# A change to a kernel

A Trainium2 kernel in raw Bass. Each change is traced through the code before it is run; then its result is given, and at the end why.

## The inputs

From the reference program:

~~~python
kernel_name = 'mk_decoder_postln_d1_seqx_r8_9dc3cb'
~~~

The reference program's inputs, by name, type and shape:

~~~text
x: float32 [4, 256, 256]
ctx_1024: float32 [4, 256, 128]
L0_attn_Wq: float32 [256, 256]
L0_attn_Wk: float32 [256, 256]
L0_attn_Wv: float32 [256, 256]
L0_attn_Wo: float32 [256, 256]
L0_xattn_in_proj_w: float32 [256, 128]
L0_xattn_conv_w: float32 [256, 4]
L0_xattn_conv_b: float32 [256]
L0_xattn_x_proj_w: float32 [40, 256]
L0_xattn_dt_proj_w: float32 [256, 8]
L0_xattn_dt_proj_b: float32 [256]
L0_xattn_A_log: float32 [256, 16]
L0_xattn_D: float32 [256]
L0_ffn_w_router: float32 [256, 8]
L0_ffn_w_gate: float32 [8, 256, 512]
L0_ffn_w_up: float32 [8, 256, 512]
L0_ffn_w_down: float32 [8, 512, 256]
~~~

## The kernel

This version passes the check below. Parts that the changes do not touch are left out, as marked.

~~~python
from contextlib import ExitStack
import concourse.bass as bass
from concourse import mybir
F32 = mybir.dt.float32
F32R = mybir.dt.float32r
BF16 = mybir.dt.bfloat16
U32 = mybir.dt.uint32
I32 = mybir.dt.int32
ALU = mybir.AluOpType
ACT = mybir.ActivationFunctionType
AX_X = mybir.AxisListType.X
P = 128
# ... lines 13 to 16 left out
BANK = 512
class Chain:
    def __init__(self, engine, semaphore):
        self.engine, self.semaphore, self.base, self.n = engine, semaphore, 0, 0
# ... lines 21 to 56 left out
):
    B, S, HID = x.shape
    DM = ctx_in.shape[2]
    DI, DC = conv_w.shape
    DS = A_log.shape[1]
# ... lines 62 to 68 left out
    T = B * S
    HALVES = DI // P
# ... lines 71 to 73 left out
    BC = 2 * DS
    NP = DS // 2
    STEPS = B * NP
    TH = T // BANK
    BH = B // TH
    GROUPS = 4
# ... lines 80 to 89 left out
    with ExitStack() as stack:
        def sb(name, shape, dt=F32):
            return stack.enter_context(nc.sbuf_tensor(name, shape, dt))
        def sem(name):
            return stack.enter_context(nc.semaphore(name))
# ... lines 95 to 99 left out
        ident = sb("ident", [P, P])
# ... lines 101 to 120 left out
        delta = sb("delta", [P, B, HALVES, S])
        du = sb("du", [P, B, HALVES, S])
        u_sb = sb("u_sb", [P, B, HALVES, S])
# ... lines 124 to 156 left out
        dA, at = carve(area, 0, DA, 2, HALVES, S)
        states, at = carve(area, at, ST, 2, HALVES, S)
        xT, at = carve(area, at, FC, S)
        hT, at = carve(area, at, FC, S)
        assert at <= area.shape[1]
        early = experts[:, 0:EARLY].rearrange("p e n -> p (e n)")
        c_ctx, at = carve(early, 0, NT, DM)
        ctxT, at = carve(early, at, T)
        win_raw, at = carve(early, at, HALVES, DM)
        winT, at = carve(early, at, DI)
        xp_raw, at = carve(early, at, DI)
        xpT, at = carve(early, at, HALVES, 3 * BC + DR)
        dtw_raw, at = carve(early, at, HALVES, DR + 1)
        dtwT, at = carve(early, at, DI)
        dt_lo, at = carve(early, at, T)
        e_abs, at = carve(early, at, TH, HALVES, BANK)
        e_fix, at = carve(early, at, TH, HALVES, BANK)
        e_log, at = carve(early, at, TH, HALVES, BANK)
        bc_r, at = carve(early, at, T)
        bc_half, at = carve(early, at, T)
# ... lines 177 to 180 left out
        u_flat = u_sb[:].rearrange("p b h s -> p (b h s)")
        wT_flat = wT[:].rearrange("p i k n -> p (i k n)")
        XG, YG = 3, 3
        x_rows, at = carve(delta_flat, 0, XG, HID)
        xgT, at = carve(delta_flat, at, 2, FC, P)
        y_rows, at = carve(delta_flat, at, YG, HID)
        assert at <= delta_flat.shape[1]
        silu_g, at = carve(du_flat, 0, 2, INTER)
        h_f, at = carve(du_flat, at, 2, INTER)
        assert at <= du_flat.shape[1]
        hgT, at = carve(u_flat, 0, 2, IC, P)
        in_tile, at = carve(u_flat, at, PICKS * P // 2)
# ... lines 193 to 196 left out
        small, at = carve(wT_flat, 0, 3, NT)
        probs, at = carve(wT_flat, at, NT, NE)
        top_val, at = carve(wT_flat, at, NT, 8)
        top_idx_f, at = carve(wT_flat, at, NT, 8)
        picked, at = carve(wT_flat, at, TOPK, NT, NE)
        picked_rank, at = carve(wT_flat, at, TOPK, NT, NE)
        rank, at = carve(wT_flat, at, PICKS)
        base_of, at = carve(wT_flat, at, PICKS)
        over, at = carve(wT_flat, at, PICKS, NE - 1)
        tile_of, at = carve(wT_flat, at, PICKS)
        place, at = carve(wT_flat, at, PICKS)
        slot, at = carve(wT_flat, at, PICKS)
        n_over, at = carve(wT_flat, at, NE, NE)
        tiles_of, at = carve(wT_flat, at, NE)
        ends, at = carve(wT_flat, at, NE)
        begins, at = carve(wT_flat, at, NE)
        reached, at = carve(wT_flat, at, SLOTS, NE)
        slot_e, at = carve(wT_flat, at, SLOTS)
        row_f, at = carve(wT_flat, at, SLOTS)
        plane, at = carve(wT_flat, at, SLOTS)
        assert at <= 3 * FC * HID
        bf_flat = o_sb[:].rearrange("p q n -> p (q n)").bitcast(BF16)
        picks_b, at = carve(bf_flat, 0, NT + 1, NE)
        marks, at = carve(bf_flat, at, 2, PICKS, SLOTS)
        assert at <= bf_flat.shape[1]
        w_diag = probT[:].rearrange("p j h n -> p (j h) n")
        in_slot, at = carve(x_in[:, 0].rearrange("p q n -> p (q n)"), 0, PICKS, SLOTS)
        psS = stack.enter_context(nc.psum_tensor("psS", [P, 4, BANK], F32))
        psD = stack.enter_context(nc.psum_tensor("psD", [P, 2, BANK], F32))
        psB, psY = psD[:, 0, :], psD[:, 1, :]
        psT = stack.enter_context(nc.psum_tensor("psT", [P, BANK], F32))
        psO = stack.enter_context(nc.psum_tensor("psO", [P, BANK], F32))
        def halves(view):
            return view.rearrange("p (h s) -> p h s", h=HALVES)
        def y_bank(s):
            return (psO if s % 2 else psY)[:, 0:HID]
        def by_tensor(g):
            return g % NP == NP - 1 and g < STEPS - NP
        def sums(g):
            return sum(not by_tensor(i) for i in range(g))
        def input_bank(i):
# ... lines 238 to 243 stand in the diff
            return rows32_b[:, r:r + 1].broadcast_to([3 * BC, P])
        def two(bank):
            return bank.rearrange("p (k n) -> p k n", k=2)
        def z_plane(i):
            return z_out[SPARE + i * T:SPARE + (i + 1) * T, :].rearrange("(t p) n -> p t n", p=P)
        def head_of(G, r):
            g = G % GROUPS
# ... lines 251 to 257 stand in the diff
                 "shifted lexp_rdy picks_rdy rank_ps in_slot_rdy in_tile_rdy marks_act marks_pool rows_ps rows_rdy "
                 "slots_rdy xgT_ps xgT_rdy gate_ps up_ps silu_rdy h_rdy hgT_ps hgT_rdy down_ps y_rdy diag_rdy z_sum final_rdy last_rdy "
# ... lines 260 to 266 stand in the diff
         shifted, lexp_rdy, picks_rdy, rank_ps, in_slot_rdy, in_tile_rdy, marks_act, marks_pool, rows_ps, rows_rdy,
         slots_rdy, xgT_ps, xgT_rdy, gate_ps, up_ps, silu_rdy, h_rdy, hgT_ps, hgT_rdy, down_ps, y_rdy, diag_rdy, z_sum, final_rdy, last_rdy,
         dve_chain, pool_chain, act_chain) = (sem(n) for n in names)
        ld_ctx = [sem(f"ld_ctx{i}") for i in range(TH)]
# ... lines 271 to 276 left out
        taken = {}
        order = []
        for b in range(B + 1):
            f = b - 1
            if b < B:
                order += [("prob", 3 * GROUPS * b + i) for i in range(3 * 2)]
            if f >= 0:
                order += [("gated", f)]
            if b < B:
                order += [("prob", 3 * GROUPS * b + i) for i in range(3 * 2, 3 * 4)]
            if f >= 0:
                order += [("x2T", f), ("logit", f)]
            if b < B:
                order += [("oT", b)]
        for i, use in enumerate(order):
            taken[use] = i + 1
        @block.sync
        def _(sp):
            for th in range(TH):
                sp.dma_start(c_ctx[:, 4 * th:4 * th + 4], ctx_in.rearrange("b (q p) d -> p (b q) d", p=P)[
                    :, 4 * th:4 * th + 4]).then_inc(ld_ctx[th], 16)
            sp.dma_start(xp_raw[0:DR + BC, :], x_proj_w).then_inc(ld_ssm, 16)
            sp.dma_start(dtw_raw[:, :, 0:DR], dt_proj_w.rearrange("(h p) r -> p h r", p=P)).then_inc(ld_ssm, 16)
            with nc.allow_non_contiguous_dma(reason="256 values, one to a partition"):
                sp.dma_start(dtw_raw[:, :, DR:DR + 1], dt_proj_b.rearrange("(h p o) -> p h o", p=P, o=1)).then_inc(ld_ssm, 16)
            for i, w in ((2, Wv), (3, Wo)):
                sp.dma_start(w_raw[:, i], w.rearrange("(c p) n -> p c n", p=P)).then_inc(ld_attn, 16)
            def load_x(b):
                if b >= 2:
                    sp.wait_ge(res_rdy, b - 1)
                sp.dma_start(x_in[:, b % 2], x[b].rearrange("(q p) d -> p q d", p=P)).then_inc(ld_x[b % 2], 16)
            load_x(0)
            with nc.allow_non_contiguous_dma(reason="256 values, one to a partition"):
                sp.dma_start(vec_sb[:, 1, :], D_skip.rearrange("(h p) -> p h", p=P)).then_inc(ld_small, 16)
            sp.dma_start(A_sb[:], A_log.rearrange("(h p) n -> p h n", p=P)).then_inc(ld_small, 16)
            sp.dma_start(wr_sb[:], w_router.rearrange("(k p) e -> p k e", p=P)).then_inc(ld_small, 16)
            load_x(1)
            def store_c(th):
                cols = slice(th * BANK, (th + 1) * BANK)
                sp.wait_ge(half_rdy, th + 1)
                sp.dma_start(c_dram[:, cols], bc_half[DS:2 * DS, cols]).then_inc(c_stored, 16)
                sp.wait_ge(c_stored, 16 * (th + 1))
            def load_c(g):
                b, m = divmod(g, NP)
                if g >= CR:
                    sp.wait_ge(hC_rdy, g - CR + 1)
                rows = c_dram[2 * m:2 * m + 2, b * S:(b + 1) * S].rearrange("(o n) s -> o n s", o=1)
                sp.dma_start(c_rows[:, g % CR], rows.broadcast_to([P, 2, S])).then_inc(ld_c[g % CR], 16)
            def load_expert(e):
                for i, w in enumerate((w_gate, w_up)):
                    sp.dma_start(gate_up_of(slice(e, e + 1), i),
                                 w[e].rearrange("(k p) n -> p k n", p=P)).then_inc(ld_expert, 16)
                sp.dma_start(down_of(slice(e, e + 1)),
                             w_down[e].rearrange("(k p) n -> p k n", p=P)).then_inc(ld_expert, 16)
            def keep_x2(b):
                sp.wait_ge(x2_rdy, b + 1)
                sp.dma_start(x2_rows[:].rearrange("(t p) n -> p t n", p=P)[:, 2 * b:2 * b + QC, :],
# ... lines 334 to 337 left out
            store_c(1)
            for b in range(B):
                for m in range(NP):
                    if NP * b + m + CR < STEPS:
# ... lines 342 to 350 stand in the diff
                    load_x(b + 2)
            sp.wait_ge(scanned, 2 * STEPS)
            load_expert(EARLY)
            sp.wait_ge(attn_ps, B)
            sp.wait_ge(y_sum, sums(STEPS - 2))
            load_expert(NE - 1)
            sp.wait_ge(y_sum, sums(STEPS))
# ... lines 358 to 360 left out
            for i in range(YG):
                sp.wait_ge(z_stored[i], 16 * len(range(i, SLOTS, YG)))
            for t in range(NT // QC):
                sp.dma_start(z_rows[0][:, 2 * t:2 * t + 2, :], z_plane(0)[:, 2 * t:2 * t + 2, :]).then_inc(ld_z[t], 16)
            for t in range(NT):
                if t == NT - 2:
                    sp.wait_ge(last_rdy, 1)
                else:
                    sp.wait_ge(final_rdy, min(t + 1, NT - 1))
                sp.dma_start(
                    out.rearrange("b (q p) d -> p (b q) d", p=P)[:, t, :], x_sb[:, t, :]
                ).then_inc(stored, 16)
            sp.wait_ge(stored, 16 * NT)
        @block.gpsimd
        def _(pool):
            chain = Chain(pool, pool_chain)
            link = chain.link
            link(pool.memset(ident[:], 0.0))
            pool.affine_select(out=ident[:], in_=ident[:], compare_op=ALU.not_equal, fill=1.0, base=0,
# ... lines 380 to 383 left out
            link(pool.tensor_copy(ident_b[:], ident[:]))
            link(pool.memset(mask_qk[:], 0.0))
            pool.affine_select(out=mask_qk[:], in_=mask_qk[:], compare_op=ALU.is_ge, fill=MASKED, base=0,
                               pattern=[[-1, P]], channel_multiplier=1).then_inc(mask_rdy, 1)
            pool.wait_ge(mask_rdy, 1)
# ... lines 389 to 391 left out
            pool.memset(v_sb[:, :, :, HD:HD + 1].rearrange("p q h d -> p (q h) d"), 1.0).then_inc(ones_rdy, 1)
            def split_bc(th):
                cols = slice(th * BANK, (th + 1) * BANK)
                mid, low = slice(BC, 2 * BC), slice(2 * BC, 3 * BC)
                pool.wait_ge(bc_rest_rdy, th + 1)
                link(pool.tensor_copy(bc_parts[mid, cols], bc_r[mid, cols]))
                link(pool.tensor_copy(bc_parts[low, cols], bc_r[low, cols]))
                pool.tensor_tensor(bc_parts[low, cols], bc_r[low, cols], bc_parts[low, cols],
                                   ALU.subtract).then_inc(bc_rdy, 1)
                pool.wait_ge(bc_rdy, th + 1)
            def fix_log(b):
                th = b // BH
                pool.wait_ge(exp_rdy, th + 1)
                fix, e = of_batch(e_fix, b), of_batch(e_abs, b)
                link(pool.tensor_scalar(fix, e, 1.0, -1.0, ALU.add, ALU.add))
                link(pool.tensor_tensor(fix, fix, e, ALU.subtract))
                pool.wait_ge(relu_rdy, HALVES * (th + 1))
# ... lines 409 to 417 stand in the diff
                    pool.wait_ge(done, count)
                pool.wait_ge(var_rdy, k + 1)
                pool.tensor_scalar(shift[:, n], mv[:, n, :, 0], -1.0, None, ALU.mult)
                link(pool.tensor_scalar(rstd[:, n], mv[:, n, :, 1], LN_EPS, None, ALU.add))
                link(pool.tensor_tensor(rstd[:, n], rstd[:, n], exponent[:], ALU.pow))
                pool.tensor_tensor(shift[:, n], shift[:, n], rstd[:, n], ALU.mult).then_inc(rstd_rdy, 1)
# ... lines 424 to 427 left out
            def multiply_c(g):
                pool.wait_ge(ld_c[g % CR], 16 * (g // CR + 1))
                pool.wait_ge(scanned, 2 * g + 2)
                pool.tensor_tensor(states[:, g % ST], states[:, g % ST], c_rows[:, g % CR].rearrange(
                    "p n (o s) -> p n o s", o=1).broadcast_to([P, 2, HALVES, S]), ALU.mult).then_inc(hC_rdy, 1)
                pool.wait_ge(hC_rdy, g + 1)
                b, m = divmod(g, NP)
                if m == NP - 1:
# ... lines 436 to 440 left out
                pool.wait_ge(pair_rdy, sums(g) + 1)
                if m == 0:
                    pool.wait_ge(skip_rdy, HALVES * (b + 1))
                else:
                    pool.wait_ge(y_sum, sums(g))
                pool.tensor_tensor(y_sb[:, b % 2], y_sb[:, b % 2], states[:, g % ST, 0], ALU.add).then_inc(y_sum, 1)
            def gate_output(b):
                pool.wait_ge(folded, b + 1)
                pool.wait_ge(gx_rdy, b + 1)
                pool.tensor_tensor(y_sb[:, b % 2], y_sb[:, b % 2], gx[:, b % 2], ALU.mult).then_inc(gated_rdy, 1)
            link(pool.memset(exponent[:], -0.5))
            for b in range(B):
                for m in range(NP):
                    if NP * b + m < STEPS - 1:
# ... lines 455 to 460 stand in the diff
                        inverse_deviation(2 * b, 0, x1_rdy, b)
                    elif m == 1 and b == 0:
                        link(pool.memset(lower[:], 1.0))
                        link(pool.affine_select(out=lower[:], in_=lower[:], compare_op=ALU.is_gt, fill=0.0, base=0,
# ... lines 465 to 467 left out
                    elif m == 2 and b == 0:
# ... lines 469 to 479 left out
            pool.tensor_tensor(marks[:, 1], in_slot, iota_row[:, SLOTS:SLOTS + PICKS].rearrange(
                "p (k o) -> p k o", o=1).broadcast_to([P, PICKS, SLOTS]), ALU.mult).then_inc(marks_pool, 1)
# ... lines 482 to 507 left out
        def _(act):
# ... lines 509 to 515 left out
            act.activation(recip[:, 0, 0:1], ident[:, 0:1], ACT.Silu)
            for th in range(TH):
# ... lines 518 to 536 left out
            def take_wT(i):
                act.wait_ge(wT_ps, i + 1)
                act.copy(wT[:, i], two(psS[:, i, :])).then_inc(wT_rdy, 1)
            def take_first_xT():
                act.wait_ge(xT_ps, 1)
                act.copy(xT, two(psO[:])).then_inc(xT_rdy, 1)
            def magnitude(th):
                act.wait_ge(delta_ps, HALVES * (th + 1))
                act.activation(e_abs[:, th], psS[:, HALVES * th:HALVES * (th + 1), :], ACT.Abs).then_inc(abs_rdy, 1)
            def exponential(th):
                act.wait_ge(abs_rdy, th + 1)
                act.activation(e_abs[:, th], e_abs[:, th], ACT.Exp, scale=-1.0).then_inc(exp_rdy, 1)
            def logarithm(th):
                act.wait_ge(exp_rdy, th + 1)
                act.activation(e_log[:, th], e_abs[:, th], ACT.Ln, bias=1.0).then_inc(log_rdy, 1)
# ... lines 552 to 567 left out
            act.activation(A_sb[:], A_sb[:], ACT.Exp).then_inc(A_rdy, 1)
            act.wait_ge(A_rdy, 1)
            act.mul(A_sb[:], A_sb[:], -1.0).then_inc(A_rdy, 1)
            act.wait_ge(A_rdy, 2)
# ... lines 572 to 601 left out
            def take_v(b):
                act.wait_ge(v_ps, b + 1)
                bank = two(psS[:, 3, :])
                for q in range(QC):
                    ins = act.copy(v_sb[:, q, :, 0:HD], bank[:, q].rearrange("p (h d) -> p h d", d=HD))
                ins.then_inc(v_rdy, 1)
# ... lines 608 to 615 left out
            def take_probT(G, j):
# ... lines 617 to 619 left out
                act.copy(probT[:, j], psT[:].rearrange("p (h n) -> p h n", h=GH)).then_inc(psT_taken, 1)
            def take_o(G):
                act.wait_ge(pv_ps, G + 1)
                act.copy(oT_sb[:], psO[:, 0:S]).then_inc(o_rdy, 1)
            def take_oT(b):
                act.wait_ge(oT_ps, b + 1)
                act.copy(hT, two(psT[:])).then_inc(psT_taken, 1)
# ... lines 627 to 638 left out
            def take_x2T(b):
                act.wait_ge(x2T_ps, b + 1)
                act.copy(x2T[:], two(psT[:])).then_inc(psT_taken, 1)
            act.wait_ge(du_rdy, 1)
            decay(0)
            for b in range(B):
                f = b - 1
                for m in range(NP):
                    g = NP * b + m
                    if 0 < g < STEPS - 2:
                        if (g + 2) % NP == 0:
                            act.wait_ge(du_rdy, (g + 2) // NP + 1)
# ... lines 651 to 659 left out
                    if g == 0:
                        decay(1)
                        act.wait_ge(D_rdy, 1)
# ... lines 663 to 693 left out
            def take_rows(s):
# ... lines 695 to 697 left out
                act.copy(xgT[:, s % 2], psT[:, 0:FC * P].rearrange("p (k n) -> p k n", k=FC)).then_inc(xgT_rdy, 1)
# ... lines 699 to 736 left out
        def _(dve):
# ... lines 738 to 740 left out
            link(dve.tensor_tensor(rows32[:], ident[0:3 * BC, 0:BC], ident[0:3 * BC, BC:2 * BC], ALU.add))
            link(dve.tensor_tensor(rows32[:], rows32[:], ident[0:3 * BC, 2 * BC:3 * BC], ALU.add))
            dve.tensor_copy(rows32_b[:], rows32[:]).then_inc(pick_rdy, 1)
            link(dve.tensor_reduce(hsum[:], ident[:].rearrange("p (c n) -> p c n", n=HD), AX_X, ALU.add))
            link(dve.tensor_reduce(hmask[:], hsum[:].rearrange("p (g a) -> p a g", a=2), AX_X, ALU.add))
            dve.tensor_scalar(hmask[:], hmask[:], SCALE, None, ALU.mult).then_inc(pick_rdy, 1)
            dve.wait_ge(winT_ps, 1)
            dve.tensor_copy(winT, psO[:, 0:DI]).then_inc(winT_rdy, 1)
            def other_taps(i):
                th, half = divmod(i, HALVES)
                b = slice(BH * th, BH * (th + 1))
                x_ps = input_bank(i).rearrange("p (b s) -> p b s", b=BH)
                dve.wait_ge(tap_rdy, i + 1)
                dve.wait_ge(ld_win, 48)
                for k in range(1, DC):
                    ins = dve.scalar_tensor_tensor(
                        out=u_sb[:, b, half, k:], in0=x_ps[:, :, 0:S - k], scalar=convw_sb[:, half, DC - 1 - k:DC - k],
                        in1=u_sb[:, b, half, k:], op0=ALU.mult, op1=ALU.add)
# ... lines 759 to 761 left out
            def take_ssm():
                dve.wait_ge(ssmT_ps, 1)
                xp_ps = psT[:, 0:HALVES * (DR + BC)].rearrange("p (h n) -> p h n", h=HALVES)
# ... lines 765 to 767 left out
                dve.tensor_copy(dtwT[0:DR + 1], psT[0:DR + 1, DI:2 * DI]).then_inc(ssmT_rdy, 1)
            def take_bc(th):
                cols = slice(th * BANK, (th + 1) * BANK)
                bank = xdbl_bank(th)[0:3 * BC, :]
                dve.wait_ge(xdbl_ps, th + 1)
                dve.tensor_copy(bc_parts[:, cols], bank).then_inc(bc_hi_rdy, 1)
                dve.tensor_scalar(bc_half[0:BC, cols], bank[0:BC, :], 0.5, None, ALU.mult).then_inc(half_rdy, 1)
                dve.wait_ge(bc_hi_rdy, th + 1)
                dve.tensor_tensor(bc_r[0:3 * BC, cols], bank, bc_parts[:, cols], ALU.subtract).then_inc(bc_rest_rdy, 1)
            def positive_part(th):
                for half in range(HALVES):
                    i = th * HALVES + half
                    dve.wait_ge(abs_rdy, th + 1)
                    dve.tensor_scalar(delta[:, BH * th:BH * (th + 1), half, :],
                                      psS[:, i, :].rearrange("p (b s) -> p b s", b=BH), 0.0, None, ALU.max
                                      ).then_inc(relu_rdy, 1)
            def take_wT(i):
                dve.wait_ge(wT_ps, i + 1)
                dve.tensor_copy(wT[:, i], two(psB)).then_inc(wvo_rdy, 1)
            def finish_delta(b):
                dve.wait_ge(fixed_rdy, b + 1)
# ... lines 789 to 794 stand in the diff
                    dve.tensor_scalar(q_m[:, a], two(psO[:]), hmask[:, a:a + 1], None, ALU.mult).then_inc(q_rdy, 1)
            def take_first_k():
                dve.wait_ge(k_ps, 1)
                dve.tensor_copy(k_sb[:], two(psT[:])).then_inc(k_rdy, 1)
            def take_first_v():
                dve.wait_ge(v_ps, 1)
                dve.wait_ge(ones_rdy, 1)
                for q in range(QC):
                    ins = dve.tensor_copy(v_sb[:, q, :, 0:HD], two(psO[:])[:, q].rearrange("p (h d) -> p h d", d=HD))
                ins.then_inc(v_rdy, 1)
# ... lines 805 to 807 left out
            other_taps(2)
            other_taps(3)
            dve.wait_ge(ld_small, 16 * 3)
            dve.tensor_scalar(vec_sb[:, 1, :], vec_sb[:, 1, :], 0.5, None, ALU.mult).then_inc(D_rdy, 1)
# ... lines 812 to 820 stand in the diff
            finish_delta(0)
            def multiply_b(g):
                b, m = divmod(g, NP)
                if m == 0:
                    dve.wait_ge(du_rdy, b + 1)
                for n in range(2):
                    dve.wait_ge(b_ps, 2 * g + n + 1)
                    dve.tensor_tensor(halves(psD[:, n, :]), du[:, b], halves(psD[:, n, :]), ALU.mult).then_inc(b_used, 1)
            def scan(g):
                if g >= ST:
                    if by_tensor(g - ST):
                        dve.wait_ge(last_ps, g // NP)
                    else:
                        dve.wait_ge(y_sum, sums(g - ST + 1))
                for n in range(2):
                    dve.wait_ge(b_used, 2 * g + n + 1)
                    dve.wait_ge(dA_rdy, 4 * g + 2 * n + 2)
                    dve.tensor_tensor_scan(
                        states[:, g % ST, n].rearrange("p h s -> p (h s)"), dA[:, g % DA, n].rearrange("p h s -> p (h s)"),
                        psD[:, n, :], 0.0, ALU.mult, ALU.add).then_inc(scanned, 1)
# ... lines 841 to 844 left out
            def normalise(G):
                t, a = divmod(G % GROUPS, 2)
                dve.wait_ge(oback_ps, G + 1)
                back = psO[:, S:].rearrange("p (q r d) -> p q r d", q=QC, d=BC)
                link(dve.reciprocal(recip[:], back[:, :, :, HD]))
                dve.tensor_tensor(
                    o_sb[:, :, t * P:(t + 1) * P].rearrange("p q (r a d) -> p q r a d", a=2, d=HD)[:, :, :, a],
                    back[:, :, :, 0:HD], recip[:].rearrange("p q (r o) -> p q r o", o=1).broadcast_to([P, QC, GH, HD]),
                    ALU.mult).then_inc(norm_rdy, 1)
# ... lines 854 to 871 left out
            def gating(b):
                dve.wait_ge(tanh_rdy, b + 1)
                dve.scalar_tensor_tensor(out=gx[:, b % 2], in0=gx[:, b % 2], scalar=1.0, in1=x1[:, b % 2],
                                         op0=ALU.add, op1=ALU.mult).then_inc(gx_rdy, 1)
            def fold_last(b):
                dve.wait_ge(y_sum, sums(NP * (b + 1)))
                dve.wait_ge(last_ps, b + 1)
                dve.tensor_tensor(y_sb[:, b % 2], y_sb[:, b % 2], halves(psO[:]), ALU.add).then_inc(folded, 1)
            def gate_output(b):
                dve.wait_ge(y_sum, sums(NP * (b + 1)))
                dve.wait_ge(gx_rdy, b + 1)
                dve.tensor_tensor(y_sb[:, b % 2], y_sb[:, b % 2], gx[:, b % 2], ALU.mult).then_inc(gated_rdy, 1)
            def add_gated(b):
                dve.wait_ge(gatedT_ps, b + 1)
                dve.tensor_tensor(x_sb[:, 2 * b:2 * b + 2], two(psT[:]), x1[:, b % 2], ALU.add).then_inc(psT_taken, 1)
                dve.wait_ge(psT_taken, taken["gated", b])
                norm_stats(2 * b + 1, tiles(b), 1)
            def take_logits(b):
                dve.wait_ge(logit_ps, b + 1)
                dve.tensor_copy(logits[:, 2 * b:2 * b + QC, :],
                                psT[:, 0:QC * NE].rearrange("p (t e) -> p t e", t=QC)).then_inc(psT_taken, 1)
            for b in range(B):
                f = b - 1
                for m in range(NP):
                    g = NP * b + m
                    multiply_b(g)
                    if g == 0:
                        maxima(0)
                    scan(g)
                    if m == 3 and f >= 0:
# ... lines 902 to 909 stand in the diff
                        fold_last(f)
                        gating(f)
                    elif m == 6:
                        if f >= 0:
# ... lines 914 to 919 stand in the diff
                g, b = STEPS - 1, B - 1
                dve.wait_ge(scanned, 2 * STEPS)
                dve.wait_ge(ld_c[g % CR], 16 * (g // CR + 1))
                link(dve.tensor_tensor(states[:, g % ST], states[:, g % ST], c_rows[:, g % CR].rearrange(
                    "p n (o s) -> p n o s", o=1).broadcast_to([P, 2, HALVES, S]), ALU.mult))
                link(dve.tensor_tensor(states[:, g % ST, 0], states[:, g % ST, 0], states[:, g % ST, 1], ALU.add))
                dve.wait_ge(y_sum, sums(g))
                dve.tensor_tensor(y_sb[:, b % 2], y_sb[:, b % 2], states[:, g % ST, 0], ALU.add).then_inc(y_sum, 1)
# ... lines 928 to 931 left out
            def largest(part, lo, hi):
# ... lines 933 to 935 left out
                link(dve.scalar_tensor_tensor(out=probs[:, lo:hi], in0=probs[:, lo:hi], scalar=DOWN_MULT,
                                              in1=per_expert(small[:, 2, lo:hi]), op0=ALU.mult, op1=ALU.mult))
# ... lines 938 to 954 left out
            def take_ranks(part, lo, hi):
                dve.wait_ge(rank_ps, part + 1)
                ranks = psB[:, lo * NE:hi * NE].rearrange("p (o t e) -> p o t e", o=1, e=NE)
                link(dve.tensor_tensor(picked_rank[:, :, lo:hi], picked[:, :, lo:hi],
                                       ranks.broadcast_to([P, TOPK, hi - lo, NE]), ALU.mult))
                link(dve.tensor_reduce(by_pick(rank, lo, hi), picked_rank[:, :, lo:hi], AX_X, ALU.add))
            def tiles_and_places(lo, hi):
# ... lines 962 to 967 left out
                return dve.scalar_tensor_tensor(out=by_pick(place, lo, hi), in0=by_pick(tile_of, lo, hi), scalar=-float(P),
                                                in1=by_pick(rank, lo, hi), op0=ALU.mult, op1=ALU.add)
# ... lines 970 to 1015 left out
            dve.wait_ge(psT_taken, taken["logit", B - 2])
# ... lines 1017 to 1026 left out
            dve.wait_ge(psT_taken, taken["logit", B - 1])
# ... lines 1028 to 1038 left out
            def hidden(s):
# ... lines 1040 to 1043 left out
                dve.tensor_tensor(h_f[:, s % 2], silu_g[:, s % 2], psS[:, 2 + s % 2, :], ALU.mult).then_inc(h_rdy, 1)
# ... lines 1045 to 1062 left out
            dve.tensor_scalar(x_sb[:, at], x_sb[:, at], mv[:, n, 0, 0:1], rstd[:, n, 0:1], ALU.subtract,
                              ALU.mult).then_inc(last_rdy, 1)
        @block.tensor
        def _(pe):
# ... lines 1067 to 1094 left out
            def transpose_w(i):
                if i < 2:
                    pe.wait_ge(ctxT_rdy, i + 1)
                elif i == 2:
                    pe.wait_ge(u_rdy, TH * HALVES)
                else:
                    pe.wait_ge(wvo_rdy, 1)
                pe.wait_ge(ld_attn, 64)
                bank = psS[:, i, :] if i < 2 else psB
# ... lines 1104 to 1107 left out
                ins.then_inc(wT_ps, 1)
# ... lines 1109 to 1115 left out
            def project_dt(th):
                pe.wait_ge(dt_rdy, th + 1)
                pe.wait_ge(wT_rdy, 2)
                for half in range(HALVES):
                    pe.matmul(psS[:, th * HALVES + half, :], dtwT[0:DR + 1, half * P:(half + 1) * P],
                              dt_lo[0:DR + 1, th * BANK:(th + 1) * BANK], start=True, stop=True).then_inc(delta_ps, 1)
            def transpose_x(b):
# ... lines 1123 to 1125 left out
                bank = psO[:] if b == 0 else psS[:, 0, :]
                for q in range(QC):
                    for k in range(FC):
                        ins = pe.transpose(bank[:, k * S + q * P:k * S + (q + 1) * P],
                                           x_in[:, b % 2, q, k * P:(k + 1) * P], ident[:])
                ins.then_inc(xT_ps, 1)
            def project_qk(b, i, c, bank, done):
                if c == 0:
                    pe.wait_ge(xT_rdy, b + 1)
                for k in range(FC):
                    ins = pe.matmul(bank[:, c * S:(c + 1) * S], wT[:, i, k, c * P:(c + 1) * P], xT[:, k, :],
# ... lines 1137 to 1139 left out
            def project_v(b, q, bank):
                for k in range(FC):
                    ins = pe.matmul(bank[:, q * HID:(q + 1) * HID], xT[:, k, q * P:(q + 1) * P], wT[:, 2, k, :],
# ... lines 1143 to 1145 left out
            def broadcast_b(g, n):
                b, m = divmod(g, NP)
                if g == BH * NP:
                    pe.wait_ge(bc_rdy, 2)
                if g > 0:
                    pe.wait_ge(scanned, 2 * (g - 1) + n + 1)
                pe.matmul(halves(psD[:, n, :]), pick(2 * m + n), wide(bc_parts[:, b * S:(b + 1) * S]).broadcast_to(
                    [3 * BC, HALVES, S]), start=True, stop=True).then_inc(b_ps, 1)
            def scores(G):
                b, g = divmod(G, GROUPS)
                t, a = divmod(g, 2)
                if g == 0:
                    pe.wait_ge(q_rdy, 2 * (b + 1))
                    pe.wait_ge(k_rdy, b + 1)
                    pe.wait_ge(v_rdy, b + 1)
                    if b > 0:
                        pe.wait_ge(res_rdy, b)
                if G == 0:
                    pe.wait_ge(mask_rdy, 1)
                    pe.wait_ge(abs_rdy, TH)
                    pe.wait_ge(relu_rdy, TH * HALVES)
# ... lines 1167 to 1180 left out
            def take_turn(use):
                if taken[use] > 1:
                    pe.wait_ge(psT_taken, taken[use] - 1)
            def transpose_probs(G, j):
# ... lines 1185 to 1197 stand in the diff
                    for r in range(GH):
                        out_ps = psO[32 * r:32 * r + BC, k * P:S].rearrange("p (j n) -> p j n", n=P)
                        ins = pe.matmul(out_ps, v_sb[:, k, head_of(G, r), :], probT[:, 2 * k:2 + k, r, :], start=(k == 0),
                                        stop=True, skip_group_check=True)
                ins.then_inc(pv_ps, 1)
            def add_last(b):
                g = NP * (b + 1) - 1
                pe.wait_ge(hC_rdy, g + 1)
                pe.wait_ge(norm_rdy, GROUPS * (b + 1))
# ... lines 1207 to 1212 stand in the diff
                    ins = pe.transpose(psO[:, S + q * P:S + (q + 1) * P], oT_sb[:, q * P:(q + 1) * P], ident[:])
                ins.then_inc(oback_ps, 1)
# ... lines 1215 to 1220 stand in the diff
                ins.then_inc(oT_ps, 1)
            def project_out(b):
                pe.wait_ge(psT_taken, taken["oT", b])
                if b + 1 < B:
                    pe.wait_ge(xT_rdy, b + 2)
                else:
                    pe.wait_ge(prob_rdy, GROUPS * GH * B)
# ... lines 1228 to 1232 left out
            def transpose_gated(b):
                pe.wait_ge(gated_rdy, b + 1)
                take_turn(("gated", b))
                for q in range(QC):
                    for k in range(HALVES):
                        ins = pe.transpose(psT[:, q * HID + k * P:q * HID + (k + 1) * P],
                                           y_sb[:, b % 2, k, q * P:(q + 1) * P], ident[:])
                ins.then_inc(gatedT_ps, 1)
            def transpose_x2(b):
                pe.wait_ge(x2_rdy, b + 1)
                take_turn(("x2T", b))
                for q in range(QC):
                    for k in range(FC):
                        ins = pe.transpose(psT[:, k * S + q * P:k * S + (q + 1) * P],
                                           x_sb[:, 2 * b + q, k * P:(k + 1) * P], ident[:])
                ins.then_inc(x2T_ps, 1)
            def route(b):
                take_turn(("logit", b))
                for q in range(QC):
                    for k in range(FC):
                        ins = pe.matmul(psT[:, q * NE:(q + 1) * NE], x2T[:, k, q * P:(q + 1) * P], wr_sb[:, k, :],
                                        start=(k == 0), stop=(k == FC - 1))
                ins.then_inc(logit_ps, 1)
            def keep_warm(n, bank=psS[:, 3, :]):
                for _ in range(n):
                    pe.matmul(bank.rearrange("p (k n) -> p k n", n=P), ident_b[:],
                              mask_qk[:].rearrange("p (o n) -> p o n", o=1).broadcast_to([P, BANK // P, P]),
                              start=True, stop=True)
# ... lines 1261 to 1263 left out
            for i in range(TH * HALVES):
# ... lines 1265 to 1267 left out
            transpose_w(1)
            transpose_x(0)
            project_u(0)
# ... lines 1271 to 1279 stand in the diff
                project_qk(0, 1, c, psT, k_ps)
            transpose_w(3)
            pe.wait_ge(q_rdy, 2)
            for q in range(QC):
                project_v(0, q, psO)
            pe.wait_ge(pick_rdy, 1)
            pe.wait_ge(bc_rdy, 1)
            pe.wait_ge(bc_rest_rdy, 2)
            pe.wait_ge(wvo_rdy, 2)
            for n in range(2):
                broadcast_b(0, n)
            for b in range(B):
                f = b - 1
                for m in range(NP):
                    g = NP * b + m
                    G = GROUPS * b + m
                    more = b + 1 < B
# ... lines 1297 to 1303 stand in the diff
                    if m == 0 and g > 0:
                        add_last(f)
                    if 2 <= m <= 5:
                        turn_back(G - 2)
                    if 1 <= m <= 4:
                        transpose_probs(G - 1, 0)
                        if m == 4:
                            keep_warm(2)
                            broadcast_b(g + 1, 0)
                        transpose_probs(G - 1, 1)
                        if m == 4:
# ... lines 1315 to 1317 left out
                            else:
                                keep_warm(2)
                        transpose_probs(G - 1, 2)
                        if m == 4:
                            keep_warm(1)
                        weigh_values(G - 1)
                        if m == 4:
                            keep_warm(4)
# ... lines 1326 to 1331 stand in the diff
                        if f >= 0:
                            transpose_x2(f)
                        if not more:
                            keep_warm(6)
# ... lines 1336 to 1341 left out
                    elif m == 6:
# ... lines 1343 to 1350 left out
                        if not more:
                            keep_warm(2)
                        if more:
                            broadcast_b(g + 1, 0)
# ... lines 1355 to 1360 stand in the diff
                        broadcast_b(g + 1, 1)
                        project_v(b + 1, 1, psS[:, 3, :])
            keep_warm(16)
            transpose_gated(B - 1)
            keep_warm(14)
            transpose_x2(B - 1)
            keep_warm(2)
            pe.wait_ge(psT_taken, taken["x2T", B - 1])
# ... lines 1369 to 1398 left out
            def transpose_rows(s):
# ... lines 1400 to 1402 left out
                for k in range(FC):
                    ins = pe.transpose(psT[:, k * P:(k + 1) * P], x_rows[:, s % XG, k * P:(k + 1) * P], ident[:])
                ins.then_inc(xgT_ps, 1)
            def project(s, e, i, bank, done):
                for k in range(FC):
                    ins = pe.matmul(psS[:, bank, :], xgT[:, s % 2, k, :], gate_up_of(bass.ds(e, 1), i)[:, k, :],
                                    start=(k == 0), stop=(k == FC - 1))
                ins.then_inc(done, 1)
            def transpose_hidden(s):
# ... lines 1412 to 1414 left out
                for c in range(IC):
                    ins = pe.transpose(psB[:, c * P:(c + 1) * P], h_f[:, s % 2, c * P:(c + 1) * P], ident[:])
# ... lines 1417 to 1485 left out
~~~

## The check

Each version is built for the chip and then run in the instruction-level simulator with its race detector on. The run must end, and the outputs must be finite and agree with the reference within bounds. A version can fail by a data race, a semaphore race, a deadlock, NaN or inf, wrong values, a read of memory that it has not written, or a refusal by the build. The simulator fills memory that was never written with NaN and refuses most reads of bytes that still belong to an earlier tile.

## Change 1, to the kernel above

~~~diff
--- before.py
+++ after.py
@@ -238,6 +238,8 @@
             return (psS[:, 2, :], psS[:, 3, :], psB, psY)[i]
         def xdbl_bank(th):
             return psY if th else psT[:]
+        def delta_bank(b):
+            return psO[:] if b == 1 else psT[:]
         def of_batch(view, b):
             return view[:, b // BH].rearrange("p h (b s) -> p b h s", b=BH)[:, b % BH]
         def pick(r):
@@ -251,7 +253,7 @@
             return 8 * (g // 2) + 2 * r + g % 2
         names = ("ld_win ld_ssm ld_small ld_attn ld_expert stored consts consts_b zeroed winT_ps winT_rdy "
                  "ctxT_ps ctxT_rdy ssmT_ps ssmT_rdy proj_ps tap_rdy conv_rdy u_rdy xdbl_ps half_rdy dt_rdy bc_hi_rdy bc_rest_rdy bc_rdy "
-                 "c_stored delta_ps abs_rdy relu_rdy exp_rdy log_rdy fixed_rdy du_rdy A_rdy D_rdy pick_rdy mask_rdy ones_rdy wT_ps wT_rdy wvo_rdy "
+                 "c_stored delta_ps delta_sum abs_rdy relu_rdy exp_rdy log_rdy fixed_rdy du_rdy A_rdy D_rdy pick_rdy mask_rdy ones_rdy wT_ps wT_rdy wvo_rdy "
                  "b_ps b_used dA_rdy scanned pair_rdy hC_rdy skip_rdy y_sum last_ps folded gated_rdy gatedT_ps "
                  "xT_ps xT_rdy q_ps k_ps v_ps q_rdy k_rdy v_rdy score_ps max_rdy prob_rdy probT_ps psT_taken pv_ps o_rdy oback_ps norm_rdy "
                  "oT_ps attn_ps res_rdy var_rdy rstd_rdy x1_rdy tanh_rdy gx_rdy x2_rdy x2_kept x2T_ps logit_ps "
@@ -260,7 +262,7 @@
                  "dve_chain pool_chain act_chain").split()
         (ld_win, ld_ssm, ld_small, ld_attn, ld_expert, stored, consts, consts_b, zeroed, winT_ps, winT_rdy,
          ctxT_ps, ctxT_rdy, ssmT_ps, ssmT_rdy, proj_ps, tap_rdy, conv_rdy, u_rdy, xdbl_ps, half_rdy, dt_rdy, bc_hi_rdy, bc_rest_rdy, bc_rdy,
-         c_stored, delta_ps, abs_rdy, relu_rdy, exp_rdy, log_rdy, fixed_rdy, du_rdy, A_rdy, D_rdy, pick_rdy, mask_rdy, ones_rdy, wT_ps, wT_rdy, wvo_rdy,
+         c_stored, delta_ps, delta_sum, abs_rdy, relu_rdy, exp_rdy, log_rdy, fixed_rdy, du_rdy, A_rdy, D_rdy, pick_rdy, mask_rdy, ones_rdy, wT_ps, wT_rdy, wvo_rdy,
          b_ps, b_used, dA_rdy, scanned, pair_rdy, hC_rdy, skip_rdy, y_sum, last_ps, folded, gated_rdy, gatedT_ps,
          xT_ps, xT_rdy, q_ps, k_ps, v_ps, q_rdy, k_rdy, v_rdy, score_ps, max_rdy, prob_rdy, probT_ps, psT_taken, pv_ps, o_rdy, oback_ps, norm_rdy,
          oT_ps, attn_ps, res_rdy, var_rdy, rstd_rdy, x1_rdy, tanh_rdy, gx_rdy, x2_rdy, x2_kept, x2T_ps, logit_ps,
@@ -342,9 +344,10 @@
                         load_c(NP * b + m + CR)
                     if m == 4 and b > 0:
                         keep_x2(b - 1)
-                    if m == 6:
+                    if m == (6 if b else NP - 1):
                         if b == 0:
                             sp.wait_ge(du_rdy, B)
+                            sp.wait_ge(bc_rdy, TH)
                         for e in range(EARLY * b // B, EARLY * (b + 1) // B):
                             load_expert(e)
                 if b + 2 < B:
@@ -409,9 +412,8 @@
                 pool.tensor_tensor(delta[:, b], delta[:, b], fix, ALU.subtract).then_inc(fixed_rdy, 1)
             pool.wait_ge(zeroed, 1 + DA)
             pool.wait_ge(ones_rdy, 1)
-            for th in range(TH):
-                split_bc(th)
-            for b in range(B):
+            split_bc(0)
+            for b in range(BH):
                 fix_log(b)
             def inverse_deviation(k, n, done, count):
                 if count > 0:
@@ -455,6 +457,11 @@
                         multiply_c(NP * b + m)
                     if m == 1 and b > 0:
                         gate_output(b - 1)
+                    if b == 0 and BH <= m - 1 < B:
+                        fix_log(m - 1)
+                    if m == 5 and b == 0:
+                        pool.wait_ge(y_sum, sums(m + 1))
+                        split_bc(1)
                     if m == 3 and b > 0:
                         inverse_deviation(2 * (b - 1) + 1, 1, x2_rdy, b - 1)
                     elif m == NP - 1 and b == B - 1:
@@ -789,6 +796,11 @@
                 dve.wait_ge(log_rdy, b // BH + 1)
                 link(dve.tensor_tensor(delta[:, b], delta[:, b], of_batch(e_log, b), ALU.add))
                 dve.tensor_tensor(du[:, b], delta[:, b], u_sb[:, b], ALU.mult).then_inc(du_rdy, 1)
+            def take_sum(b):
+                dve.wait_ge(delta_sum, b)
+                bank = halves(delta_bank(b))
+                dve.tensor_copy(delta[:, b], bank)
+                dve.tensor_tensor(du[:, b], bank, u_sb[:, b], ALU.mult).then_inc(du_rdy, 1)
             def take_first_q():
                 dve.wait_ge(q_ps, 1)
                 for a in range(2):
@@ -812,9 +824,9 @@
             take_bc(0)
             positive_part(0)
             take_bc(1)
-            take_wT(2)
             take_first_q()
             positive_part(1)
+            take_wT(2)
             take_wT(3)
             take_first_k()
             take_first_v()
@@ -902,8 +914,10 @@
                         add_gated(f)
                     if 0 < m < GROUPS or g > 0 and m == 0:
                         maxima(GROUPS * b + m)
-                    if 0 < g < B:
-                        finish_delta(g)
+                    if g == 1:
+                        take_sum(1)
+                    if g == 6:
+                        take_sum(2)
                     if 2 <= m <= 5:
                         normalise(GROUPS * b + m - 2)
                     if m == 1 and f >= 0:
@@ -914,6 +928,8 @@
                             take_logits(f)
                     elif m == 7:
                         residual(b)
+                        if b == 0:
+                            take_sum(3)
             def per_expert(view):
                 return view.rearrange("p (t o) -> p t o", o=1).broadcast_to([P, view.shape[1], NE])
             def add_last_state():
@@ -1185,13 +1201,17 @@
                 if j == 0:
                     pe.wait_ge(prob_rdy, GH * (G + 1))
                 take_turn(("prob", 3 * G + j))
+                if G == GROUPS:
+                    pe.wait_ge(du_rdy, 4)
                 for r in range(GH):
                     ins = pe.transpose(psT[:, r * P:(r + 1) * P], probs_q[:, (GH * G + r) % PR, j * P:(j + 1) * P], ident[:])
                 ins.then_inc(probT_ps, 1)
             def weigh_values(G):
                 if G > 0:
                     pe.wait_ge(norm_rdy, G)
-                if G > 0 and G % GROUPS == 0:
+                if G == 0:
+                    pe.wait_ge(du_rdy, 2)
+                elif G % GROUPS == 0:
                     pe.wait_ge(folded, G // GROUPS)
                 for k in range(QC):
                     pe.wait_ge(psT_taken, taken["prob", 3 * G + 1 + k])
@@ -1207,6 +1227,16 @@
                 for n in range(2):
                     ins = pe.matmul(halves(psO[:]), ident[:], states[:, g % ST, n], start=(n == 0), stop=(n == 1))
                 ins.then_inc(last_ps, 1)
+            def sum_delta(b):
+                pe.wait_ge(fixed_rdy, b + 1)
+                pe.wait_ge(log_rdy, b // BH + 1)
+                if b == 1:
+                    pe.wait_ge(v_rdy, 1)
+                else:
+                    pe.wait_ge(psT_taken, taken[("prob", 3 * GROUPS - 1) if b == 2 else ("oT", 0)])
+                bank = halves(delta_bank(b))
+                pe.matmul(bank, ident[:], delta[:, b], start=True, stop=False)
+                pe.matmul(bank, ident[:], of_batch(e_log, b), start=False, stop=True).then_inc(delta_sum, 1)
             def turn_back(G):
                 pe.wait_ge(o_rdy, G + 1)
                 for q in range(QC):
@@ -1215,6 +1245,8 @@
             def transpose_o(b):
                 pe.wait_ge(norm_rdy, GROUPS * (b + 1))
                 take_turn(("oT", b))
+                if b == 0:
+                    pe.wait_ge(du_rdy, 3)
                 for t in range(FC):
                     for q in range(QC):
                         ins = pe.transpose(psT[:, t * S + q * P:t * S + (q + 1) * P], o_sb[:, q, t * P:(t + 1) * P], ident[:])
@@ -1271,9 +1303,9 @@
             project_qk(0, 0, 0, psO, q_ps)
             project_dt(0)
             project_u(1)
+            project_dt(1)
             project_qk(0, 0, 1, psO, q_ps)
             transpose_w(2)
-            project_dt(1)
             for i in range(2):
                 pe.wait_ge((dt_rdy, bc_rest_rdy)[i], 1)
             for c in range(FC):
@@ -1297,7 +1329,8 @@
                     if m < GROUPS:
                         scores(G)
                     if g == 0:
-                        keep_warm(14, psT[:])
+                        keep_warm(5, psT[:])
+                        sum_delta(1)
                     if m < GROUPS:
                         broadcast_b(g + 1, 0)
                         broadcast_b(g + 1, 1)
@@ -1326,6 +1359,8 @@
                         if m == 2 and f >= 0:
                             transpose_gated(f)
                     elif m == 5:
+                        if b == 0:
+                            sum_delta(2)
                         if not more:
                             broadcast_b(g + 1, 0)
                             broadcast_b(g + 1, 1)
@@ -1355,6 +1390,8 @@
                             broadcast_b(g + 1, 1)
                             project_qk(b + 1, 1, 1, psS[:, 2, :], k_ps)
                         project_out(b)
+                        if b == 0:
+                            sum_delta(3)
                     elif m == 7 and more:
                         project_v(b + 1, 0, psS[:, 3, :])
                         broadcast_b(g + 1, 0)
~~~

### Trace

**Step 1. The hunks.**
- New `delta_bank(b)`: psO for b=1, psT otherwise.
- New semaphore `delta_sum`, placed after `delta_ps` in both the name string and the tuple.
- SP: the first `load_expert` block moves from m=6 to m=NP-1 for b=0, and also waits `bc_rdy, TH`.
- Pool prologue: `split_bc(0)` and `fix_log(0..BH-1)` only.
- Pool loop: `fix_log(m - 1)` when `BH <= m-1 < B`, and `split_bc(1)` at m=5 after a `y_sum` wait.
- DVE: new `take_sum(b)`; `take_wT(2)` moves behind `take_first_q` and `positive_part(1)`; `finish_delta(1..3)` become `take_sum(1)` at g=1, `take_sum(2)` at g=6 and `take_sum(3)` at g=7.
- PE: `transpose_probs` waits du_rdy 4 at G=4, `weigh_values(0)` waits du_rdy 2, `transpose_o(0)` waits du_rdy 3. New `sum_delta` is called in m=0, 5 and 6 of b=0. `project_dt(1)` moves up. `keep_warm` falls from 14 to 5.

**Step 2. Sizes.** psS has four banks, indexed by `th * HALVES + half`. HALVES=2 and TH=2 fit, with S=256, B=4, BH=2. The m==7 and NP-1 branches fit NP=8, so STEPS=32. `sums(6)`=6, since `by_tensor` is true only at g%8==7. The two name lists gain the same entry in the same place, so the unpacking matches.

**Step 3. Are the operands legal?** `halves(bank)` is [128,2,256], 512 fp32, one bank. `delta[:, b]` and `of_batch(e_log, b)` have the same shape. `delta` and `xgT` (carved from it) are fp32 by the `sb` default, and `xgT` already multiplies views of `experts`, so an fp32 partner is accepted there. `ident` is fp32. The first matmul has start=True and the second start=False, which is the accumulation rule of the Trainium skill's PSUM page. In `take_sum` the `tensor_tensor` has one PSUM input and one SBUF input, which is legal.

**Step 4. Batch 1 in psO.** `sum_delta(1)` runs at g=0. It waits `fixed_rdy` 2 (pool `fix_log(1)`, still in the prologue), `log_rdy` 1 and `v_rdy` 1. The last reader of psO is `take_first_v`, whose last copy increments `v_rdy`; `take_first_q` is earlier on the same FIFO. The next psO writer is `weigh_values(0)` at m=1. It waits du_rdy 2, which is the increment of `take_sum(1)`. `turn_back(0)` comes at m=2. So no bank conflict arises on psO.

**Step 5. Can that pair wait in a circle?** DVE reaches `take_sum(1)` after `multiply_b(1)`, `scan(1)` and `maxima(1)`. These need `broadcast_b(1, ...)` from PE m=0, `decay(1)` from ACT, and `scores(1)`, the first work of PE m=1. All precede `weigh_values(0)` on PE. No cycle.

**Step 6. Batch 2 in psT.** `order` gives prob 0..11 turns 1..12 and ("oT",0) turn 13. `sum_delta(2)` at m=5 waits psT_taken ≥ 12, after which every probability copy has left psT. `weigh_values(3)` at m=4 already waited for 12. `fixed_rdy` 3 comes from pool m=3 and `log_rdy` is 2. The next psT turn is `transpose_o(0)`, which now waits du_rdy 3. DVE gives that at g=6 after `scan(6)`. The call sites of `transpose_o` and of `broadcast_b(6, ...)` are in left-out lines. The norm wait needs `turn_back(3)` in m=5, and a call after `broadcast_b(6, ...)` closes the chain; a call in the m=6 branch does so. The printed lines show nothing against it.

**Step 7. Batch 3 in psT.** `sum_delta(3)` follows `project_out(0)` and waits psT_taken 13, ACT's `take_oT`. `fixed_rdy` 4 comes from pool m=4. DVE reads at g=7 after `residual(0)`, which depends on `project_out(0)`, already issued. The next psT writer is `transpose_probs(4, 0)` at g=9, with turn 14. `take_turn` waits only for 13, which would not cover the DVE read, but `pe.wait_ge(du_rdy, 4)` does. `keep_warm(…, psT)` occurs only at g=0.

**Step 8. `take_sum` has an unsignalled copy.** `dve.tensor_copy(delta[:, b], bank)` carries no increment; only the following `tensor_tensor` does. ACT's decay reads `delta` after du_rdy. The Trainium skill's DVE page says the next op does not start until the pipe empties, and its PSUM page calls the queue strict FIFO, so the second op's completion covers the first. The multiply reads the bank, not the new `delta`, so no same-engine read-after-write exists. The overwrite of `delta[:, b]` against the PE read is closed by `delta_sum`: the first matmul ends before the second, since the TensorE page states program-order completion.

**Step 9. When is each du needed?** ACT at g=6 waits du_rdy 2, at g=14 it waits 3, at g=22 it waits 4. DVE `multiply_b(8)` waits 2. The increments come at g=1, 6 and 7, all earlier on DVE. The count stays in batch order.

**Step 10. Pool.** m=3 runs `fix_log(2)`, m=4 `fix_log(3)`; they need exp_rdy 2 and relu_rdy 4, both from the prologue. At m=5 the `y_sum` wait is 6, and `multiply_c(5)` on the same queue makes the sixth increment, so it is met. `split_bc(1)` writes columns 512..1023 of `bc_parts`. PE reads columns 0..511 until g=16, where `broadcast_b` waits bc_rdy 2. The prologue still waits bc_rdy 1 and bc_rest_rdy 2.

**Step 11. Early area reuse.** The expert loads overwrite e_log, e_fix and bc_r. du_rdy 4 implies all sums and fixes; bc_rdy 2 covers bc_r. Does SP stall someone? Before that point it issues `load_c(7+CR)`, which needs hC_rdy 8, reached from `scan(7)`. `load_x(2)` already waited for res_rdy 1. Nothing in DVE's g=7 needs a later SP transfer.

**Step 12. `project_dt(1)` moved ahead of `transpose_w(2)`, which held the `u_rdy, 4` wait.** psS banks 2 and 3 were input banks 0 and 1, read by the taps. `project_dt(1)` waits dt_rdy 2, which must come from xdbl_ps 2, and that product consumes u of both halves. The body of `project_u` is left out, but it cannot be right without that wait. Banks 2 and 3 are therefore free.

**Step 13. `take_wT(2)` later on DVE.** `transpose_w(3)` waits wvo_rdy 1, which now needs `take_first_q` (q_ps, issued before) and `positive_part(1)` (abs_rdy 2, ACT after delta_ps 4, issued before). ACT's prologue order is partly left out; `magnitude(1)` needs only `project_dt(1)`. No cycle is visible.

**Step 14. Weighing.** No fault follows from the printed lines. The riskiest access is the DVE read of psT for batch 3, which stands outside the `taken` order; `pe.wait_ge(du_rdy, 4)` in `transpose_probs` closes it. The remaining doubt is in unseen ACT and PE ordering. The forecast is a pass.

Verdict before the run: it passes the check (chance of passing: 83 in 100).

### Result

The version passed the check. It also gave the right result on a Trainium2 chip.

## Why change 1 passed

A near version failed with a data race:

~~~text
RaceCondition: Serialization hazard (Pool instruction with Q7 core 2 reading SBUF partitions 32-47 then Pool instruction with Q7 core 0 reading SBUF partitions 32-47): the earlier instruction is Pool instruction #59 and engine Pool is only synchronized with Pool instructions through #58 when the current instruction issues; two Q7 cores both reading, or both writing, the same 16 SBUF partitions at the same time can corrupt data and hang the Pool engine (seen on trn2 hardware). Make the Pool engine wait for the earlier instruction's completion before it issues the current one.
Earlier instruction:
[cut]
~~~

From that version to this one:

~~~diff
--- before.py
+++ after.py
@@ -461,4 +461,5 @@
                         fix_log(m - 1)
                     if m == 5 and b == 0:
+                        pool.wait_ge(y_sum, sums(m + 1))
                         split_bc(1)
                     if m == 3 and b > 0:
~~~

The place most easily broken is the Pool queue at `m == 5`, `b == 0`, where `split_bc(1)` now sits inside the scan loop. Just before it, `multiply_c(5)` ends with the add into `y_sb` over all 128 partitions; there core 2 reads partitions 32-47.

`split_bc(1)` opens with a copy of `bc_r[mid, cols]`, `mid` being `slice(BC, 2 * BC)`. `NP = DS // 2`, with `NP` = 8 taken from the loop branches, gives `BC` = 32. The operand therefore starts at partition 32, and core 0 reads 32-47.

Its own wait, `bc_rest_rdy`, is raised by DVE and says nothing about the add. `pool.wait_ge(y_sum, sums(m + 1))` does: `sums(6)` is 6, the add's own increment. At the far end, `pool.wait_ge(bc_rdy, th + 1)` holds back later Pool work.

The near version lacks only that `y_sum` line. Its message names this pattern, core 2 then core 0 on partitions 32-47, synchronized through #58 but not #59. #59 is likely the `y_sb` add; the printed text does not name the instruction.

Before the change, `split_bc(1)` followed `split_bc(0)`, whose closing `bc_rdy` wait protected it.

The trace in hindsight. The forecast was right, but its riskiest access was psT, not the Pool core hazard. Step 10 counted `sums(6)` = 6 and called the wait "met" without seeing what it orders.

Step 11 is false: "`load_x(2)` already waited for res_rdy 1". In the code `load_x(b + 2)` follows the `m` loop, so it comes after this expert load.

Step 8 is false in "the DVE page says the next op does not start until the pipe empties", used as completion cover: that page adds that an op not held starts earlier and that the gap is no data-visibility fence.

Steps 3, 6, 12 and 13 leaned on left-out lines; the pass settles them for the simulator, and on the chip only a right result was seen.

To carry over. When a Pool operation whose operand starts at a nonzero partition is moved between other Pool operations, check that Pool waits for the completion of the preceding one and that the following one waits in turn; a wait on another engine's semaphore, such as `bc_rest_rdy` here, does not do this where that engine has not itself waited for the preceding one.
